# A change to a kernel

A Trainium2 kernel in raw Bass. Each change is traced through the code before it is run; then its result is given, and at the end why.

## The inputs

From the reference program:

~~~python
kernel_name = 'mk_adj_ffn_d4_adj_r2_1c8ece'
~~~

The reference program's inputs, by name, type and shape:

~~~text
x: float32 [8, 1024, 128]
adj: int32 [8, 1024, 1024]
L0_gnn_W: float32 [256, 128]
L0_gnn_b: float32 [128]
L0_ffn_sW1: float32 [128, 128]
L0_ffn_sb1: float32 [128]
L0_ffn_sW2: float32 [128, 128]
L0_ffn_sb2: float32 [128]
L0_ffn_sW3: float32 [128, 128]
L0_ffn_sb3: float32 [128]
L0_ffn_eW1: float32 [4, 128, 128]
L0_ffn_eb1: float32 [4, 128]
L0_ffn_eW2: float32 [4, 128, 64]
L0_ffn_eb2: float32 [4, 64]
L0_ffn_eW3: float32 [4, 64, 128]
L0_ffn_eb3: float32 [4, 128]
L0_ffn_gW: float32 [128, 4]
L0_ffn_gb: float32 [4]
L1_gnn_W_msg: float32 [128, 128]
L1_gnn_W_upd: float32 [128, 128]
L1_gnn_bias: float32 [128]
L1_ffn_W_in: float32 [128, 644]
L1_ffn_conv_w: float32 [384, 4]
L1_ffn_conv_b: float32 [384]
L1_ffn_dt_bias: float32 [4]
L1_ffn_A_log: float32 [4]
L1_ffn_D: float32 [4]
L1_ffn_norm_w: float32 [256]
L1_ffn_W_out: float32 [256, 128]
L1_ffn_W_lin: float32 [128, 128]
L1_ffn_b_lin: float32 [128]
L2_gnn_Wq: float32 [128, 128]
L2_gnn_bq: float32 [128]
L2_gnn_Wk: float32 [128, 128]
L2_gnn_bk: float32 [128]
L2_gnn_Wv: float32 [128, 128]
L2_gnn_bv: float32 [128]
L2_gnn_Wo: float32 [128, 128]
L2_gnn_bo: float32 [128]
L2_gnn_gamma: float32 [128]
L2_gnn_beta: float32 [128]
L2_ffn_ln1_w: float32 [128]
L2_ffn_ln2_w: float32 [128]
L2_ffn_wq: float32 [128, 128]
L2_ffn_wk: float32 [64, 128]
L2_ffn_wv: float32 [64, 128]
L2_ffn_wo: float32 [128, 128]
L2_ffn_router_w: float32 [8, 128]
L2_ffn_w1: float32 [8, 341, 128]
L2_ffn_w2: float32 [8, 128, 341]
L2_ffn_w3: float32 [8, 341, 128]
L3_gnn_W: float32 [128, 128]
L3_gnn_b: float32 [128]
L3_gnn_a: float32 [4, 64]
L3_ffn_Wr: float32 [128, 8]
L3_ffn_br: float32 [8]
L3_ffn_ln_g: float32 [8, 128]
L3_ffn_ln_b: float32 [8, 128]
L3_ffn_W1: float32 [8, 128, 512]
L3_ffn_b1: float32 [8, 512]
L3_ffn_W2: float32 [8, 512, 128]
L3_ffn_b2: float32 [8, 128]
~~~

## The kernel

This version passes the check below. Parts that the changes do not touch are left out, as marked.

~~~python
from collections import namedtuple
from contextlib import ExitStack, contextmanager
import numpy as np
import concourse.bass as bass
from concourse import mybir
F32 = mybir.dt.float32
BF16 = mybir.dt.bfloat16
I32 = mybir.dt.int32
U32 = mybir.dt.uint32
ALU = mybir.AluOpType
ACT = mybir.ActivationFunctionType
AX_X = mybir.AxisListType.X
P = 128
GRAPHS, NODES, CH = 8, 1024, 128
TILES = NODES // P
HALVES, HALF = 2, 512
NEIGH = 25
SLOTS = 32
HEADS, HD = 4, 32
# ... lines 20 to 24 left out
HID_CHUNKS = [(0, 128), (128, 128), (256, HID - 256)]
L3_HID = 512
M_HEADS, M_HD, M_STATE, M_CONV = 4, 64, 64, 4
# ... lines 28 to 36 left out
COLS = [
# ... lines 38 to 54 left out
def offsets(table):
    at, out = 0, {}
# ... lines 57 to 87 left out
def norm_vector(v, K, N, src, dst, eps, rms=False):
    link = linker(v, N.chain)
    for t in range(TILES):
        last = v.bn_stats(K.stats[:, t, :], src[:, t, :])
    link(last)
    for t in range(TILES):
        last = v.bn_aggr(K.mv[:, t, :], K.stats[:, t, :])
# ... lines 95 to 116 left out
        last = pe.transpose(K.ps[:, banks[t // 4], (t % 4) * P:(t % 4 + 1) * P], src[:, t, :], K.ident)
        if t % 4 == 3:
            last.then_inc(done, 1)
def turn_scalar(act, K, dst, banks, turned, done, scale=None):
    for h in range(HALVES):
        act.wait_ge(turned, h + 1)
        out = dst[:, h * HALF:(h + 1) * HALF]
        if scale is None:
            act.activation(out, K.ps[:, banks[h], :], ACT.Copy).then_inc(done, 1)
        else:
            act.activation(out, K.ps[:, banks[h], :], ACT.Copy, scale=scale).then_inc(done, 1)
# ... lines 128 to 141 left out
        last = pe.matmul(K.ps[:, 6, t * 8:t * 8 + experts], K.xnT[:, t * P:(t + 1) * P], w, start=True, stop=True)
    last.then_inc(R.logits, 1)
def router_vector(v, K, R, experts, bias, mode):
# ... lines 145 to 156 left out
    v.tensor_tensor(lg, lg, over(K.r1[:, :]), ALU.subtract).then_inc(R.shifted, 1)
# ... lines 158 to 162 left out
        last = v.max(K.top[:, t, :], K.prob[:, t, :])
    link(last)
    for t in range(TILES):
        last = v.max_index(K.topi[:, t, :], K.top[:, t, :], K.prob[:, t, :])
    link(last)
    link(v.tensor_copy(K.topf[:, :, :], K.topi[:, :, 0:2]))
    first, second = K.top[:, :, 0], K.top[:, :, 1]
    if mode == "softmax":
        v.tensor_tensor(K.r1[:, :], second, first, ALU.subtract).then_inc(R.shifted, 1)
# ... lines 172 to 190 left out
def router_scalar(act, K, R, experts, mode):
    act.wait_ge(R.shifted, 1)
    lg = K.logit[:, :, 0:experts]
    act.activation(lg, lg, ACT.Exp).then_inc(R.exps, 1)
    if mode == "softmax":
        act.wait_ge(R.shifted, 2)
        act.activation(K.r1[:, :], K.r1[:, :], ACT.Exp).then_inc(R.exps, 1)
def gates_tensor(pe, K, R):
    pe.wait_ge(R.gate, 1)
    for t in range(TILES):
        last = pe.transpose(K.ps[0:8, 6 + t // 4, (t % 4) * P:(t % 4 + 1) * P], K.gate[:, t, :], K.ident)
    last.then_inc(R.turned, 1)
def gates_scalar(act, K, R):
    act.wait_ge(R.turned, 1)
    for h in range(HALVES):
        act.activation(K.gateT[:, h * HALF:(h + 1) * HALF], K.ps[0:8, 6 + h, :], ACT.Copy).then_inc(R.gateT, 1)
# ... lines 207 to 212 left out
def spread_gate_scalar(act, K, R, n):
# ... lines 214 to 216 left out
    act.activation(K.wb[:, n % 2, :], K.ps[:, 7, :], ACT.Copy).then_inc(R.spread_out, 1)
def norm_sems(sem, layer):
    return named_sems(sem, f"{layer}_norm", ("chain", "var", "std", "xn", "turned", "xT"))
# ... lines 220 to 226 left out
        last = v.bn_stats(K.g_stats[:, t, :], K.xg[:, t, :])
    link(last)
    for t in range(TILES):
        last = v.bn_aggr(K.g_mv[:, t, :], K.g_stats[:, t, :])
# ... lines 231 to 250 left out
def next_index_vector(v, K, G, t, link):
# ... lines 252 to 258 left out
    link(v.tensor_scalar(K.idx[:, t, :], K.first[:, :], -1.0, float(NODES), ALU.mult, ALU.add))
    link(v.tensor_scalar(K.floor[:, t:t + 1], K.first[:, NEIGH:NEIGH + 1], 0.0, -3.0e38, ALU.is_gt, ALU.mult))
# ... lines 261 to 273 left out
def layer0_gnn(nc, K, sem, g):
    N = norm_sems(sem, "pool")
    x_in, agg_turned, aggT_ready = sem("x_in"), sem("agg_turned"), sem("aggT_ready")
    mixed, chain = sem("pool_mixed"), sem("pool_chain")
    with ExitStack() as c:
        aggT = c.enter_context(nc.sbuf_tensor("aggT", [P, NODES], F32))
        tmp = c.enter_context(nc.sbuf_tensor("pool_tmp", [P, HALVES, HALF], F32))
        with nc.Block() as block:
# ... lines 282 to 285 left out
            def _(v):
                v.wait_ge(x_in, 16)
                norm_vector(v, K, N, K.x, K.xn, LN_EPS)
                link = linker(v, chain)
                for h in range(HALVES):
# ... lines 291 to 293 left out
                    link(v.tensor_tensor(th, K.ps[:, 4 + h, :].rearrange("p (t c) -> p t c", t=4),
                                         K.row("l0_b").unsqueeze(1).to_broadcast((P, 4, CH)), ALU.add))
                    v.scalar_tensor_tensor(out=xh, in0=th, scalar=0.0, in1=xh, op0=ALU.max, op1=ALU.add)
            @block.scalar
            def _(act):
                norm_scalar(act, K, N)
                turn_scalar(act, K, aggT, (2, 3), agg_turned, aggT_ready)
                turn_scalar(act, K, K.xnT, (0, 1), N.turned, N.xT)
            @block.tensor
            def _(pe):
                turn_tensor(pe, K, K.agg, (2, 3), None, agg_turned)
                turn_tensor(pe, K, K.xn, (0, 1), N.xn, N.turned)
# ... lines 306 to 314 left out
def layer0_ffn(nc, K, sem, g):
# ... lines 316 to 318 left out
    chain, turned_back = sem("mlp_chain"), sem("mlp_turned_back")
# ... lines 320 to 322 left out
    with ExitStack() as c:
# ... lines 324 to 328 left out
        with nc.Block() as block:
# ... lines 330 to 344 left out
            def _(pe):
                turn_tensor(pe, K, K.xn, (4, 5), N.xn, N.turned)
# ... lines 347 to 381 left out
                turn_back_tensor(pe, K, accT, (0, 1), chain, (J - HALVES - 1, J - HALVES), turned_back)
            @block.scalar
            def _(act):
                norm_scalar(act, K, N)
                turn_scalar(act, K, K.xnT, (4, 5), N.turned, N.xT)
# ... lines 387 to 410 left out
            def _(v):
                norm_vector(v, K, N, K.x, K.xn, LN_EPS)
                router_vector(v, K, R, L0_E, K.row("gb"), "softmax")
                link = linker(v, chain)
# ... lines 415 to 428 left out
def layer1_gnn(nc, K, sem, g):
# ... lines 430 to 432 left out
    chain, summed, act_done, turned_back = (sem(n) for n in ("mean_chain", "mean_summed", "mean_act",
                                                             "mean_turned_back"))
    with ExitStack() as c:
        parts = [c.enter_context(nc.sbuf_tensor(f"mean_part{i}", [P, TILES * CH], BF16)) for i in range(3)]
# ... lines 437 to 439 left out
        with nc.Block() as block:
            @block.tensor
            def _(pe):
                turn_tensor(pe, K, K.xn, (0, 1), N.xn, N.turned)
# ... lines 444 to 459 left out
                for h in range(HALVES):
                    for i in range(3):
                        for t in range(TILES):
                            last = pe.matmul(K.ps[:, 6 + h, :], parts[i][:, t * CH:(t + 1) * CH],
# ... lines 464 to 468 left out
            def _(act):
                norm_scalar(act, K, N)
                turn_scalar(act, K, K.xnT, (0, 1), N.turned, N.xT)
# ... lines 472 to 476 left out
            def _(v):
                norm_vector(v, K, N, K.x, K.xn, LN_EPS)
                link = linker(v, chain)
# ... lines 480 to 500 left out
def layer1_ffn(nc, K, sem, g):
# ... lines 502 to 508 left out
    with ExitStack() as c:
# ... lines 510 to 518 left out
        A = sb("A", [P, M_HEADS])
# ... lines 520 to 540 left out
        with nc.Block() as block:
            @block.tensor
            def _(pe):
                turn_tensor(pe, K, K.xn, (0, 1), N.xn, N.turned)
# ... lines 545 to 549 left out
                for i, (name, part, rows) in enumerate(CONVS):
                    for h in range(HALVES):
# ... lines 552 to 554 left out
                        pe.matmul(K.ps[0:rows, 2 + n % 4, :], K.w("W_" + name)[:, part * 128:part * 128 + rows],
# ... lines 556 to 570 left out
                for t in range(TILES):
                    cols = slice(t * P, (t + 1) * P)
# ... lines 573 to 576 left out
                    for i in range(2):
                        pe.transpose(K.ps[:, 2, i * P:(i + 1) * P], cv[i][:, cols], K.ident)
                    pe.transpose(K.ps[:, 3, 0:M_STATE], cv[2][0:M_STATE, cols], K.ident[0:M_STATE, 0:M_STATE]
                                 ).then_inc(S.tok_ps, 1)
                    pe.matmul(K.ps[:, 0, 0:P], cv[2][0:M_STATE, cols], cv[3][0:M_STATE, cols],
# ... lines 582 to 593 left out
                    if t >= 1:
                        pe.wait_ge(S.off, t)
                        pe.wait_ge(S.y, t)
                        pe.matmul(K.ps[:, 6, 0:M_INNER], cv[3][0:M_STATE, cols], state[:, (t - 1) % 2, :],
# ... lines 598 to 603 left out
                for i in range(2):
                    for h in range(HALVES):
                        for q in range(4):
                            t = 4 * h + q
                            pe.wait_ge(S.yn, t + 1)
                            last = pe.transpose(K.ps[:, 2 * i + h, q * P:(q + 1) * P],
                                                yall[:, t, i * P:(i + 1) * P], K.ident)
# ... lines 611 to 625 left out
            def _(act):
                norm_scalar(act, K, N)
                act.activation(A[:, :], K.row("A_log"), ACT.Exp).then_inc(S.dt_exp, 1)
                turn_scalar(act, K, K.xnT, (0, 1), N.turned, N.xT)
                act.wait_ge(S.dt_chain, 2)
                act.activation(sp_t[1][:, :], sp_t[1][:, :], ACT.Exp, scale=-1.0).then_inc(S.dt_exp, 1)
                for i, (name, part, rows) in enumerate(CONVS):
                    if i >= 2:
                        act.wait_ge(S.conv_done, i - 1)
                    for h in range(HALVES):
                        n = HALVES * i + h
                        act.wait_ge(S.conv_ps, n + 1)
                        at = M_CONV - 1 + h * HALF
                        if n == 0:
                            act.wait_ge(S.padded, 1)
                        act.activation(pre[i % 2][0:rows, at:at + HALF], K.ps[0:rows, 2 + n % 4, :], ACT.Copy
# ... lines 642 to 646 left out
                for i, (name, part, rows) in enumerate(CONVS):
# ... lines 648 to 652 left out
                for t in range(TILES):
# ... lines 654 to 659 left out
                    act.activation(xtok[:, b, :], K.ps[:, 2, 0:M_INNER], ACT.Copy).then_inc(S.tok, 1)
                    act.activation(btok[:, b, :], K.ps[:, 3, 0:M_STATE], ACT.Copy).then_inc(S.tok, 1)
# ... lines 662 to 668 left out
                for i in range(2):
                    for h in range(HALVES):
                        act.wait_ge(S.yT_ps, 2 * i + h + 1)
                        act.activation(cv[i][:, h * HALF:(h + 1) * HALF], K.ps[:, 2 * i + h, :], ACT.Copy,
                                       scale=K.col("norm_w")[:, i:i + 1]).then_inc(S.yT, 1)
                for h in range(HALVES):
                    act.wait_ge(S.out_ps, h + 1)
                    act.activation(outT[:, h * HALF:(h + 1) * HALF], K.ps[:, 4 + h, :], ACT.Copy
# ... lines 677 to 700 left out
            def _(v):
# ... lines 702 to 725 left out
                for i, (name, part, rows) in enumerate(CONVS):
                    taps = K.col("conv_" + name)[0:rows, part * M_CONV:(part + 1) * M_CONV]
                    out = cv[i][0:rows, :]
                    v.wait_ge(S.conv_in, HALVES * (i + 1))
                    clink(v.tensor_scalar(out, pre[i % 2][0:rows, 0:NODES], taps[:, 0:1],
                                          K.col("convb_" + name)[0:rows, part:part + 1], ALU.mult, ALU.add))
# ... lines 732 to 787 left out
                for h in range(HALVES):
                    v.wait_ge(S.lin_ps, h + 1)
                    xh = K.x[:, 4 * h:4 * h + 4, :]
# ... lines 791 to 797 stand in the diff
    if n >= 2:
        pe.wait_ge(A.shifted, n - 1)
    rows = slice(h * HD, (h + 1) * HD)
    for at in range(0, width, HALF):
        n_cols = min(HALF, width - at)
# ... lines 803 to 826 stand in the diff
    each = [min(HALVES, -(-widths[m // HEADS] // HALF)) for m in range(n + 1)]
    return sum(each[:n]) + min(half + 1, each[n])
def attend_copy(engine, copy, K, A, n, half, probsT, width, widths):
    engine.wait_ge(A.turned, turned_count(widths, n, half))
# ... lines 831 to 837 stand in the diff
    o_turned, oT_ready, mixed, chain = sem("att_o_turned"), sem("att_oT"), sem("att_mixed"), sem("att_chain2")
    UNITS = TILES * HEADS
    widths = [NODES] * TILES
    scale = float(np.float32(HD) ** np.float32(-0.5))
    with ExitStack() as c:
# ... lines 843 to 845 left out
        val = sb("v", [P, TILES, CH])
        shifted = sb("shifted", [P, 2, NODES])
        probs = sb("probs", [P, 2, NODES])
        probsT = sb("probsT", [P, 2, NODES])
        top, ntop, total = sb("top", [P, UNITS]), sb("ntop", [P, UNITS]), sb("total", [P, UNITS])
        rtotal = sb("rtotal", [P, UNITS])
        out = sb("out", [P, TILES, CH])
        outT = sb("outT", [P, NODES])
        with nc.Block() as block:
            @block.tensor
            def _(pe):
                turn_tensor(pe, K, K.xn, (0, 1), N.xn, N.turned)
# ... lines 858 to 862 left out
                for t in range(TILES):
                    last = pe.matmul(K.ps[:, 6 + t // 4, (t % 4) * P:(t % 4 + 1) * P], K.xnT[:, t * P:(t + 1) * P],
                                     K.w("Wv"), start=True, stop=True)
# ... lines 866 to 877 stand in the diff
                    for q in range(4):
                        t = 4 * h + q
                        last = pe.matmul(K.ps[:, 2 + h, q * P:(q + 1) * P], outT[:, t * P:(t + 1) * P], K.w("Wo"),
# ... lines 881 to 883 left out
            def _(act):
                norm_scalar(act, K, N)
                turn_scalar(act, K, K.xnT, (0, 1), N.turned, N.xT)
# ... lines 887 to 891 left out
                for n in range(UNITS + 1):
                    if n < UNITS:
                        act.wait_ge(A.top, n + 1)
                        if n >= 2:
                            act.wait_ge(A.turned, HALVES * (n - 1))
                        act.activation(probs[:, n % 2, :], shifted[:, n % 2, :], ACT.Exp, bias=ntop[:, n:n + 1],
                                       scale=scale, accum_out=total[:, n:n + 1]).then_inc(A.probs, 1)
                    if n >= 1:
                        attend_copy(act, lambda o, i: act.activation(o, i, ACT.Copy), K, A, n - 1, 0, probsT,
                                    NODES, widths)
# ... lines 902 to 904 left out
            def _(v):
                norm_vector(v, K, N, K.x, K.xn, LN_EPS)
                v.wait_ge(qkv_ps, 5)
                v.tensor_tensor(val[:, :, :], K.ps[:, 6:8, :].rearrange("p b (t c) -> p (b t) c", c=CH),
                                K.row("bv").unsqueeze(1).to_broadcast((P, TILES, CH)), ALU.add).then_inc(v_ready, 1)
                link = linker(v, A.chain)
                def normalise(t):
# ... lines 912 to 921 stand in the diff
                        if n >= 2:
                            v.wait_ge(A.probs, n - 1)
                        b = 2 * (n % 2)
                        v.tensor_tensor_reduce(shifted[:, n % 2, :], K.ps[:, b:b + 2, :].rearrange("p b n -> p (b n)"),
                                               K.masked[:, t, :], 1.0, MASKED * 4, ALU.add, ALU.max,
# ... lines 927 to 936 stand in the diff
                    link2(v.tensor_tensor(K.xn[:, 4 * h:4 * h + 4, :],
                                          K.ps[:, 2 + h, :].rearrange("p (t c) -> p t c", t=4),
                                          K.row("bo").unsqueeze(1).to_broadcast((P, 4, CH)), ALU.add))
                norm_vector(v, K, N2, K.xn, out, LN_EPS)
                v.wait_ge(N2.xn, TILES)
                every = (P, TILES, CH)
# ... lines 943 to 947 left out
def layer2_att(nc, K, sem, g):
    N, A, N2 = norm_sems(sem, "rot"), attend_sems(sem, "rot"), norm_sems(sem, "rot_rms")
    qkv_ps, rotated, v_ready, trig_in = sem("rot_qkv_ps"), sem("rot_qk"), sem("rot_v"), sem("rot_trig")
    o_turned, oT_ready, mixed, chain = sem("rot_o_turned"), sem("rot_oT"), sem("rot_mixed"), sem("rot_chain2")
    rope_chain = sem("rot_rope")
    UNITS = TILES * HEADS
    widths = [(t + 1) * P for t in range(TILES)]
    scale = float(1.0 / np.sqrt(np.float32(HD)))
    with ExitStack() as c:
# ... lines 957 to 961 left out
        val = sb("v", [P, TILES, 64])
        shifted = sb("shifted", [P, 2, NODES])
        probs = sb("probs", [P, 2, NODES])
        probsT = sb("probsT", [P, 2, NODES])
        top, ntop, total = sb("top", [P, UNITS]), sb("ntop", [P, UNITS]), sb("total", [P, UNITS])
        rtotal = sb("rtotal", [P, UNITS])
        out = sb("out", [P, TILES, CH])
        outT = sb("outT", [P, NODES])
        with nc.Block() as block:
# ... lines 971 to 974 left out
            def _(pe):
                turn_tensor(pe, K, out, (0, 1), N2.xn, N2.turned)
# ... lines 977 to 983 left out
                for t in range(TILES):
                    last = pe.matmul(K.ps[:, 6, t * 64:(t + 1) * 64], hT[:, t * P:(t + 1) * P], K.w("wv"),
                                     start=True, stop=True)
# ... lines 987 to 999 stand in the diff
                    for q in range(4):
                        t = 4 * h + q
                        last = pe.matmul(K.ps[:, 2 + h, q * P:(q + 1) * P], outT[:, t * P:(t + 1) * P], K.w("wo"),
# ... lines 1003 to 1005 left out
            def _(act):
                norm_scalar(act, K, N)
                norm_scalar(act, K, N2)
                turn_scalar(act, K, hT, (0, 1), N2.turned, N2.xT, scale=K.col("ln1"))
                act.wait_ge(qkv_ps, 4 * HALVES + 1)
                act.activation(val[:, :, :], K.ps[:, 6, :].rearrange("p (t c) -> p t c", c=64), ACT.Copy
                               ).then_inc(v_ready, 1)
                for n in range(UNITS + 1):
                    if n < UNITS:
                        width = widths[n // HEADS]
                        act.wait_ge(A.top, n + 1)
                        if n >= 2:
                            act.wait_ge(A.turned, turned_count(widths, n - 2, 1))
                        act.activation(probs[:, n % 2, 0:width], shifted[:, n % 2, 0:width], ACT.Exp,
                                       bias=ntop[:, n:n + 1], scale=scale, accum_out=total[:, n:n + 1]
                                       ).then_inc(A.probs, 1)
                    if n >= 1:
                        attend_copy(act, lambda o, i: act.activation(o, i, ACT.Copy), K, A, n - 1, 0, probsT,
                                    widths[(n - 1) // HEADS], widths)
                turn_scalar(act, K, outT, (0, 1), o_turned, oT_ready)
            @block.vector
            def _(v):
# ... lines 1028 to 1032 left out
                for h in range(HALVES):
                    cols = slice(h * HALF, (h + 1) * HALF)
                    for i, dst in enumerate((qT, kT)):
                        v.wait_ge(qkv_ps, 4 * h + 2 * i + 2)
                        v.tensor_tensor(tmp[:, :], K.ps[:, 3 + 2 * i, :], trig[:, 1, cols], ALU.mult)
                        rlink(v.tensor_tensor(dst[:, cols], K.ps[:, 2 + 2 * i, :], trig[:, 0, cols], ALU.mult))
                        v.tensor_tensor(dst[:, cols], dst[:, cols], tmp[:, :], ALU.add).then_inc(rotated, 1)
                        v.wait_ge(rotated, 2 * h + i + 1)
                link = linker(v, A.chain)
                def normalise(t):
# ... lines 1043 to 1052 stand in the diff
                        v.wait_ge(A.scores, n + 1)
                        if n >= 2:
                            v.wait_ge(A.probs, n - 1)
                        b = 2 * (n % 2)
                        v.tensor_tensor_reduce(shifted[:, n % 2, 0:width],
                                               K.ps[:, b:b + 2, :].rearrange("p b n -> p (b n)")[:, 0:width],
                                               K.causal[:, NODES - width:NODES], 1.0, MASKED * 4, ALU.add, ALU.max,
# ... lines 1060 to 1073 stand in the diff
                    xh = K.xn[:, 4 * h:4 * h + 4, :]
                    link2(v.tensor_tensor(xh, xh, K.ps[:, 2 + h, :].rearrange("p (t c) -> p t c", t=4), ALU.add))
                v.tensor_tensor(K.x[:, :, :], K.x[:, :, :], K.xn[:, :, :], ALU.add)
def layer2_moe(nc, K, sem, g, g_next, G):
    N, R = norm_sems(sem, "glu"), router_sems(sem, "glu")
    w_in, a_ps, b_ps, silu, hid, y_ps = (sem(f"glu_{n}") for n in ("w_in", "a_ps", "b_ps", "silu", "hid", "y_ps"))
    chain, index_chain, turned_back = sem("glu_chain"), sem("glu_index"), sem("glu_turned_back")
    jobs = [(e, h) for e in range(L2_E) for h in range(HALVES)]
    J, C = len(jobs), len(HID_CHUNKS)
    with ExitStack() as c:
# ... lines 1084 to 1086 left out
        rms = c.enter_context(nc.sbuf_tensor("glu_rms", [P, TILES, CH], F32))
        accT = c.enter_context(nc.sbuf_tensor("glu_accT", [P, NODES], F32))
        tmp = c.enter_context(nc.sbuf_tensor("glu_tmp", [P, HALF], F32))
        with nc.Block() as block:
# ... lines 1091 to 1103 left out
            def _(pe):
                turn_tensor(pe, K, rms, (4, 5), N.xn, N.turned)
                pe.wait_ge(N.xT, HALVES)
                router_tensor(pe, K, R, K.w("router"), L2_E)
                def up(n, m):
                    e, h = jobs[n]
                    at, wide = HID_CHUNKS[m]
                    i = n * C + m
                    pe.wait_ge(w_in, 16 * (e + 1))
                    for off, base, done in ((0, 0, a_ps), (HID, 2, b_ps)):
                        if i >= 2:
                            pe.wait_ge(hid, i - 1)
                        pe.matmul(K.ps[0:wide, base + i % 2, :], w[:, e % 2, off + at:off + at + wide],
                                  K.xnT[:, h * HALF:(h + 1) * HALF], start=True, stop=True).then_inc(done, 1)
                def down(n):
# ... lines 1119 to 1125 left out
                    for m, (at, wide) in enumerate(HID_CHUNKS):
# ... lines 1127 to 1135 left out
                turn_back_tensor(pe, K, accT, (0, 1), chain, (J - 1, J), turned_back)
            @block.scalar
            def _(act):
                norm_scalar(act, K, N)
                turn_scalar(act, K, K.xnT, (4, 5), N.turned, N.xT, scale=K.col("ln2"))
# ... lines 1141 to 1156 left out
            def _(v):
                norm_vector(v, K, N, K.xn, rms, RMS_EPS, rms=True)
                router_vector(v, K, R, L2_E, None, "floor")
                link, ilink = linker(v, chain), linker(v, index_chain)
                v.memset(accT[:, :], 0.0).then_inc(R.chain, 1)
# ... lines 1162 to 1187 left out
def layer3_gnn(nc, K, sem, g, G):
    N, A = norm_sems(sem, "gat"), attend_sems(sem, "gat")
    names = ("h_ps", "hT", "val", "src_ps", "src", "dst_w", "dst_ps", "dst", "first", "both", "pool_chain", "logit")
    S = named_sems(sem, "gat", names)
    UNITS = TILES * HEADS
    widths = [NODES] * TILES
    AUG = HD + 1
    with ExitStack() as c:
# ... lines 1196 to 1198 left out
        val = sb("v", [P, TILES, HEADS, AUG])
        dstw = sb("dstw", [P, HEADS, P])
        dst = sb("dst", [P, HEADS, NODES])
        src = sb("src", [P, UNITS])
        shifted = sb("shifted", [P, 2, NODES])
        steep = sb("steep", [P, NODES])
        flat = sb("flat", [P, NODES])
        probs = sb("probs", [P, 2, NODES])
        probsT = sb("probsT", [P, 2, NODES])
        top, z, topv = sb("top", [P, UNITS]), sb("z", [P, UNITS]), sb("topv", [P, UNITS])
        b1, b2 = sb("b1", [P, UNITS]), sb("b2", [P, UNITS])
        rtotal = sb("rtotal", [P, HEADS])
        res = sb("res", [P, CH])
        with nc.Block() as block:
# ... lines 1213 to 1217 left out
            def _(pe):
                turn_tensor(pe, K, K.xn, (0, 1), N.xn, N.turned)
# ... lines 1220 to 1233 left out
                for h in range(HEADS):
                    for q in range(HALVES):
                        n = HALVES * h + q
                        if n >= 4:
                            pe.wait_ge(S.dst, n - 3)
                        pe.matmul(K.ps[:, n % 4, :], dstw[:, h, :], hT[:, q * HALF:(q + 1) * HALF],
# ... lines 1240 to 1247 stand in the diff
                turn_scalar(act, K, K.xnT, (0, 1), N.turned, N.xT)
                for h in range(HALVES):
                    act.wait_ge(S.h_ps, h + 1)
                    act.activation(hT[:, h * HALF:(h + 1) * HALF], K.ps[:, 2 + h, :], ACT.Identity,
                                   bias=K.col("gat_b")).then_inc(S.hT, 1)
                for n in range(HALVES * HEADS):
# ... lines 1254 to 1260 stand in the diff
                            act.wait_ge(A.probs, n)
# ... lines 1262 to 1270 stand in the diff
                for h in range(HEADS):
                    last = v.tensor_scalar(dstw[:, h, :], K.ones, K.col("a_dst")[:, h:h + 1], None, ALU.mult)
                last.then_inc(S.dst_w, 1)
                v.memset(val[:, :, :, HD:AUG], 1.0).then_inc(S.val, 1)
                v.wait_ge(S.h_ps, HALVES + 1)
                for b in range(HALVES):
                    last = v.tensor_tensor(val[:, 4 * b:4 * b + 4, :, 0:HD],
                                           K.ps[:, 4 + b, :].rearrange("p (t h d) -> p t h d", t=4, d=HD),
                                           K.row("gat_brow").rearrange("p (h d) -> p h d", d=HD).unsqueeze(1)
                                           .to_broadcast((P, 4, HEADS, HD)), ALU.add)
                last.then_inc(S.val, 1)
                v.wait_ge(S.src_ps, 1)
                v.tensor_copy(src[:, :], K.ps[:, 6, 0:UNITS]).then_inc(S.src, 1)
                v.wait_ge(S.src, 1)
# ... lines 1285 to 1291 stand in the diff
                                    ).then_inc(A.normed, 1)
                    v.wait_ge(A.normed, t + 1)
                    link(v.tensor_tensor(K.x[:, t, :], K.x[:, t, :], res[:, :], ALU.add))
                def first(n):
                    t, h = n // HEADS, n % HEADS
                    if h == 0 and t == 0:
                        v.wait_ge(S.dst, HALVES * HEADS)
                    if n >= 2:
                        v.wait_ge(S.both, n - 1)
                    col = slice(n, n + 1)
                    v.tensor_tensor_reduce(shifted[:, n % 2, :], dst[:, h, :], K.masked[:, t, :], 1.0, MASKED * 4,
                                           ALU.add, ALU.max, top[:, col]).then_inc(A.shifted, 1)
                    v.wait_ge(A.shifted, n + 1)
                    link(v.tensor_tensor(z[:, col], top[:, col], src[:, col], ALU.add))
                    link(v.scalar_tensor_tensor(out=topv[:, col], in0=z[:, col], scalar=0.2, in1=z[:, col],
                                                op0=ALU.mult, op1=ALU.max))
                    v.tensor_tensor(b1[:, col], src[:, col], topv[:, col], ALU.subtract)
# ... lines 1309 to 1326 stand in the diff
def layer3_ffn(nc, K, sem, g, G):
    N, N2, R = norm_sems(sem, "gel"), norm_sems(sem, "gel_in"), router_sems(sem, "gel")
    w_in, up_ps, hid, y_ps, xe = (sem(f"gel_{n}") for n in ("w_in", "up_ps", "hid", "y_ps", "xe"))
    chain, pool_chain, turned_back, out_ready, out_done = (sem(f"gel_{n}") for n in (
        "chain", "pool", "turned_back", "out_ready", "out_done"))
    jobs = [(e, h) for e in range(L3_E) for h in range(HALVES)]
    J, C = len(jobs), L3_HID // P
    with ExitStack() as c:
        w = c.enter_context(nc.sbuf_tensor("gel_w", [P, 2, EXP3], F32))
        hidden = c.enter_context(nc.sbuf_tensor("gel_hid", [P, 2, C, HALF], F32))
        xt2 = c.enter_context(nc.sbuf_tensor("gel_xt2", [P, TILES, CH], F32))
# ... lines 1338 to 1341 left out
        with nc.Block() as block:
# ... lines 1343 to 1358 left out
            def _(pe):
                turn_tensor(pe, K, K.xn, (4, 5), N.xn, N.turned)
                pe.wait_ge(N.xT, HALVES)
                router_tensor(pe, K, R, K.w("Wr"), L3_E)
                turn_tensor(pe, K, xt2, (0, 1), N2.xn, N2.turned)
# ... lines 1364 to 1391 left out
                turn_back_tensor(pe, K, accT, (0, 1), chain, (J - 1, J), turned_back)
            @block.scalar
            def _(act):
                norm_scalar(act, K, N)
                turn_scalar(act, K, K.xnT, (4, 5), N.turned, N.xT)
                norm_scalar(act, K, N2)
                turn_scalar(act, K, x2T, (0, 1), N2.turned, N2.xT)
# ... lines 1399 to 1425 left out
            def _(v):
# ... lines 1427 to 1430 left out
                link, glink = linker(v, chain), linker(v, pool_chain)
                v.memset(accT[:, :], 0.0).then_inc(R.chain, 1)
# ... lines 1433 to 1443 left out
                v.engine_nop().then_inc(out_ready, 1)
def prologue(nc, K, sem, G):
    loaded, made = sem("loaded"), sem("made")
    chain, pool_chain = sem("start_chain"), sem("start_pool")
    with nc.Block() as block:
# ... lines 1449 to 1466 left out
        def _(v):
# ... lines 1468 to 1472 left out
            link = linker(v, chain)
            link(v.tensor_tensor(K.causal32[:, :], K.le, K.ident, ALU.subtract))
# ... lines 1475 to 1478 left out
            v.engine_nop().then_inc(made, 1)
# ... lines 1480 to 1486 left out
def program(nc, d_x, d_adj, d_weights, d_cols, d_rowvecs, d_consts, d_trig, d_exp2, d_exp3, d_out,
            graphs=GRAPHS):
    K = Memory()
    K.d_x, K.d_adj, K.d_weights, K.d_cols, K.d_rowvecs = d_x, d_adj, d_weights, d_cols, d_rowvecs
    K.d_consts, K.d_trig, K.d_exp2, K.d_exp3, K.d_out = d_consts, d_trig, d_exp2, d_exp3, d_out
    K.d_rows = nc.dram_tensor("normalised_rows", (NODES + 1, CH), F32, kind="Internal").ap()
    with ExitStack() as c:
        def sb(name, shape, dt=F32):
            return c.enter_context(nc.sbuf_tensor(name, shape, dt))
        K.ps = c.enter_context(nc.psum_tensor("banks", [P, 8, HALF], F32))
        K.x, K.xn, K.xnT = sb("x", [P, TILES, CH]), sb("xn", [P, TILES, CH]), sb("xnT", [P, NODES])
        K.adj, K.masked = sb("adj", [P, TILES, NODES], BF16), sb("masked", [P, TILES, NODES], BF16)
        K.w_all, K.c_all = sb("weights", [P, sizes(WEIGHTS)]), sb("cols", [P, sizes(COLS)])
        K.r_all, K.consts = sb("rowvecs", [P, sizes(ROWS)]), sb("consts", [P, sizes(CONSTS)])
        K.ones32 = sb("ones32", [P, P])
        K.ones_bf = sb("ones_bf", [P, P], BF16)
        K.causal, K.causal32 = sb("causal", [P, NODES], BF16), sb("causal32", [P, P])
        K.zero_row = sb("zero_row", [1, CH])
        K.stats, K.mv = sb("stats", [P, TILES, 6]), sb("mv", [P, TILES, 2])
        K.veps, K.std, K.rstd, K.nsq = (sb(n, [P, TILES]) for n in ("veps", "std", "rstd", "nsq"))
        K.prob, K.top, K.gate, K.gate2, K.logit = (sb(n, [P, TILES, 8]) for n in ("prob", "top", "gate", "gate2",
                                                                                 "logit"))
        K.topi, K.topf = sb("topi", [P, TILES, 8], U32), sb("topf", [P, TILES, 2])
        K.r1, K.r2, K.w1, K.w2 = (sb(n, [P, TILES]) for n in ("r1", "r2", "w1", "w2"))
        K.gateT = sb("gateT", [8, NODES])
        K.wb = sb("wb", [P, 2, HALF])
        K.xg, K.agg = sb("xg", [P, TILES, CH]), sb("agg", [P, TILES, CH])
        K.g_stats, K.g_mv = sb("g_stats", [P, TILES, 6]), sb("g_mv", [P, TILES, 2])
        K.g_veps, K.g_std, K.g_rstd = (sb(n, [P, TILES]) for n in ("g_veps", "g_std", "g_rstd"))
        K.adj_next, K.ranks = sb("adj_next", [P, NODES], I32), sb("ranks", [P, NODES])
        K.first, K.floor = sb("first", [P, SLOTS]), sb("floor", [P, TILES])
        K.idx = sb("idx", [P, TILES, SLOTS], U32)
        K.neigh, K.aggraw = sb("neigh", [P, 2, NEIGH, CH]), sb("aggraw", [P, CH])
        def named(tensor, table):
            at = offsets(table)[0]
            return lambda name: tensor[:, at[name][0]:at[name][0] + at[name][1]]
        K.w, K.col, K.row = named(K.w_all, WEIGHTS), named(K.c_all, COLS), named(K.r_all, ROWS)
        const = named(K.consts, CONSTS)
        K.ident, K.le, K.gt = const("ident"), const("le"), const("gt")
        K.onehot = const("onehot")[0:8, :]
        K.ones = K.ones32[:, :]
# ... lines 1528 to 1543 left out
def laid_out(i):
    f = np.float32
    def pack(table, parts, rows):
        cols = []
        for name, n in table:
# ... lines 1549 to 1552 left out
            cols.append(out)
        return np.concatenate(cols, 1)
    w_in = i["L1_ffn_W_in"]
    zx = [0, M_INNER, 2 * M_INNER, 2 * M_INNER + M_STATE, 2 * M_INNER + 2 * M_STATE, w_in.shape[1]]
    half = HD // 2
    def rotated(w):
        h = w.reshape(-1, 2, half, CH)
        return np.concatenate([h[:, 1:], h[:, :1]], 1).reshape(w.shape)
    wk = np.repeat(i["L2_ffn_wk"].reshape(2, 1, HD, CH), 2, 1).reshape(CH, CH)
    parts = {
        "l0_top": i["L0_gnn_W"][:CH], "l0_bot": i["L0_gnn_W"][CH:],
# ... lines 1564 to 1569 left out
        "W_out": i["L1_ffn_W_out"].reshape(2, CH, CH).transpose(1, 0, 2), "W_lin": i["L1_ffn_W_lin"],
# ... lines 1571 to 1578 left out
    a_src, a_dst = np.zeros((CH, HEADS), f), np.zeros((CH, HEADS), f)
    for h in range(HEADS):
        a_src[h * HD:(h + 1) * HD, h] = a[h, :HD]
        a_dst[h * HD:(h + 1) * HD, h] = a[h, HD:]
    one = lambda v: v.reshape(-1, 1)
    cols = pack(COLS, {
        "sb1": one(i["L0_ffn_sb1"]), "sb2": one(i["L0_ffn_sb2"]), "sb3": one(i["L0_ffn_sb3"]),
        "eb1": i["L0_ffn_eb1"].T, "eb2": i["L0_ffn_eb2"].T, "eb3": i["L0_ffn_eb3"].T, "gnn_bias": one(i["L1_gnn_bias"]),
        "conv_xh": conv_w[:M_INNER].reshape(2, CH, M_CONV).transpose(1, 0, 2),
        "conv_B": conv_w[M_INNER:M_INNER + M_STATE], "conv_C": conv_w[M_INNER + M_STATE:],
        "convb_xh": conv_b[:M_INNER].reshape(2, CH).T, "convb_B": one(conv_b[M_INNER:M_INNER + M_STATE]),
        "convb_C": one(conv_b[M_INNER + M_STATE:]), "norm_w": i["L1_ffn_norm_w"].reshape(2, CH).T,
# ... lines 1591 to 1593 left out
        "b1": i["L3_ffn_b1"].reshape(L3_E, 4, CH).transpose(2, 0, 1), "b2": i["L3_ffn_b2"].T,
# ... lines 1595 to 1606 left out
    consts = pack(CONSTS, {"ident": np.eye(P, dtype=f), "le": (k[:, None] <= k).astype(f),
                           "gt": (k[:, None] > k).astype(f), "onehot": onehot}, P)
    inv = 1.0 / 10000.0 ** (np.arange(0, HD, 2, dtype=f) / HD)
    angle = np.outer(np.arange(NODES, dtype=f), inv)
    angle = np.concatenate([angle, angle], -1).T
    sign = np.where(np.arange(HD) < half, -1.0, 1.0).astype(f)[:, None]
    trig = np.concatenate([np.tile(np.cos(angle), (HEADS, 1)), np.tile(np.sin(angle) * sign, (HEADS, 1))], 1)
    trig = trig.astype(f)
    w2 = np.zeros((L2_E, 3 * P, CH), f)
    w2[:, :HID] = i["L2_ffn_w2"].transpose(0, 2, 1)
    exp2 = np.concatenate([i["L2_ffn_w1"].transpose(0, 2, 1), i["L2_ffn_w3"].transpose(0, 2, 1),
                           w2.reshape(L2_E, 3, P, CH).transpose(0, 2, 1, 3).reshape(L2_E, P, 3 * CH)], 2)
    exp3 = np.concatenate([i["L3_ffn_W1"],
                           i["L3_ffn_W2"].reshape(L3_E, 4, P, CH).transpose(0, 2, 1, 3).reshape(L3_E, P, 4 * CH)], 2)
    return {"x": i["x"], "adj": i["adj"], "weights": weights, "cols": cols, "rowvecs": rows, "consts": consts,
            "trig": trig, "exp2": exp2, "exp3": exp3}
def declare(nc, arrays):
    args = [nc.dram_tensor(f"in_{name}", a.shape, mybir.dt.from_np(a.dtype), kind="ExternalInput").ap()
            for name, a in arrays.items()]
    out = nc.dram_tensor("out", (GRAPHS, NODES, CH), F32, kind="ExternalOutput").ap()
# ... lines 1627 to 1635 left out
~~~

## The check

Each version is built for the chip and then run in the instruction-level simulator with its race detector on. The run must end, and the outputs must be finite and agree with the reference within bounds. A version can fail by a data race, a semaphore race, a deadlock, NaN or inf, wrong values, a read of memory that it has not written, or a refusal by the build. The simulator fills memory that was never written with NaN and refuses most reads of bytes that still belong to an earlier tile. The race detector takes semaphore waits and drains, with what follows from them, as order. Queue order serves between TensorE's matmuls and transposes, except in the row-tile case below; on another engine it does not order a compute instruction's write after an earlier compute instruction's read, whatever the distance. It also counts as data races, when nothing orders them, two engines on one PSUM bank and 32-partition quadrant, reads included; two matmuls from different row tiles of one tiling mode into one bank and quadrant; and two Pool instructions in which different Q7 cores both read or both write the same 16 partitions, the cores being counted from each operand's start partition. A wait on an engine's compute instruction covers its earlier compute instructions. Most reads of SBUF or PSUM bytes last written under another tensor's name are refused, padding included.

## Change 1, to the kernel above

~~~diff
--- before.py
+++ after.py
@@ -791,7 +791,7 @@
                     dlink2(v.tensor_tensor(xh, xh, K.ps[:, h, :].rearrange("p (t c) -> p t c", t=4), ALU.add))
                     dlink2(v.tensor_tensor(xh, xh, K.row("b_lin").unsqueeze(1).to_broadcast((P, 4, CH)), ALU.add))
 def attend_sems(sem, layer):
-    names = ("scores", "shifted", "top", "probs", "turned", "copied", "out", "normed", "chain")
+    names = ("scores", "shifted", "top", "probs", "turned", "copied0", "copied1", "out", "normed", "chain")
     return named_sems(sem, f"{layer}_att", names)
 def attend_scores_tensor(pe, K, A, n, qT, kT, width):
     t, h = n // HEADS, n % HEADS
@@ -803,24 +803,25 @@
         last = pe.matmul(K.ps[:, 2 * (n % 2) + at // HALF, 0:n_cols], qT[rows, t * P:(t + 1) * P],
                          kT[rows, at:at + n_cols], start=True, stop=True)
     last.then_inc(A.scores, 1)
-def attend_values_tensor(pe, K, A, n, probs, probsT, values, width, last_col):
-    t, h = n // HEADS, n % HEADS
+def attend_turn_tensor(pe, K, A, n, probs, width):
     pe.wait_ge(A.probs, n + 1)
     if n >= 1:
-        pe.wait_ge(A.copied, 2 * n)
+        pe.wait_ge(A.copied0, n)
+        pe.wait_ge(A.copied1, n)
+    for at in range(0, width, HALF):
+        for j in range(at // P, min(at + HALF, width) // P):
+            last = pe.transpose(K.ps[:, 4 + at // HALF, (j % 4) * P:(j % 4 + 1) * P],
+                                probs[:, n % 2, j * P:(j + 1) * P], K.ident)
+        last.then_inc(A.turned, 1)
+def attend_values_tensor(pe, K, A, n, probsT, values, width, last_col):
+    t, h = n // HEADS, n % HEADS
+    if h == 0 and t >= 2:
+        pe.wait_ge(A.normed, t - 1)
+    pe.wait_ge(A.copied0, n + 1)
+    pe.wait_ge(A.copied1, n + 1)
     blocks = width // P
-    for hb in range(HALVES):
-        part = range(4 * hb, min(4 * hb + 4, blocks))
-        for j in part:
-            last = pe.transpose(K.ps[:, 4 + hb, (j % 4) * P:(j % 4 + 1) * P], probs[:, n % 2, j * P:(j + 1) * P],
-                                K.ident)
-        if len(part):
-            last.then_inc(A.turned, 1)
-    if h == 0 and t >= 1:
-        pe.wait_ge(A.normed, t)
-    pe.wait_ge(A.copied, 2 * n + 2)
     for j in range(blocks):
-        last = pe.matmul(K.ps[:, 6, h * last_col:(h + 1) * last_col], probsT[:, n % 2, j * P:(j + 1) * P],
+        last = pe.matmul(K.ps[:, 6 + t % 2, h * last_col:(h + 1) * last_col], probsT[:, n % 2, j * P:(j + 1) * P],
                          values(j, h), start=(j == 0), stop=(j == blocks - 1))
     last.then_inc(A.out, 1)
 def turned_count(widths, n, half):
@@ -831,7 +832,7 @@
     if n >= 2:
         engine.wait_ge(A.out, n - 1)
     cols = min(HALF, width - half * HALF)
-    copy(probsT[:, n % 2, half * HALF:half * HALF + cols], K.ps[:, 4 + half, 0:cols]).then_inc(A.copied, 1)
+    copy(probsT[:, n % 2, half * HALF:half * HALF + cols], K.ps[:, 4 + half, 0:cols]).then_inc((A.copied0, A.copied1)[half], 1)
 def layer2_gnn(nc, K, sem, g):
     N, A, N2 = norm_sems(sem, "att"), attend_sems(sem, "att"), norm_sems(sem, "att_out")
     qkv_ps, qk_ready, v_ready = sem("att_qkv_ps"), sem("att_qk"), sem("att_v")
@@ -866,12 +867,14 @@
                 last.then_inc(qkv_ps, 1)
                 pe.wait_ge(qk_ready, 2 * HALVES)
                 pe.wait_ge(v_ready, 1)
-                for n in range(UNITS + 1):
+                for n in range(UNITS + 3):
                     if n < UNITS:
                         attend_scores_tensor(pe, K, A, n, qT, kT, NODES)
-                    if n >= 1:
-                        attend_values_tensor(pe, K, A, n - 1, probs, probsT,
-                                             lambda j, h: val[:, j, h * HD:(h + 1) * HD], NODES, HD)
+                    if 2 <= n < UNITS + 2:
+                        attend_turn_tensor(pe, K, A, n - 2, probs, NODES)
+                    if n >= 3:
+                        attend_values_tensor(pe, K, A, n - 3, probsT, lambda j, h: val[:, j, h * HD:(h + 1) * HD],
+                                             NODES, HD)
                 turn_tensor(pe, K, out, (0, 1), A.normed, o_turned)
                 for h in range(HALVES):
                     pe.wait_ge(oT_ready, h + 1)
@@ -912,10 +915,10 @@
                     v.wait_ge(A.out, HEADS * (t + 1))
                     link(v.reciprocal(rtotal[:, HEADS * t:HEADS * (t + 1)], total[:, HEADS * t:HEADS * (t + 1)]))
                     v.tensor_tensor(out[:, t, :].rearrange("p (h d) -> p h d", d=HD),
-                                    K.ps[:, 6, 0:CH].rearrange("p (h d) -> p h d", d=HD),
+                                    K.ps[:, 6 + t % 2, 0:CH].rearrange("p (h d) -> p h d", d=HD),
                                     rtotal[:, HEADS * t:HEADS * (t + 1)].unsqueeze(2).to_broadcast((P, HEADS, HD)),
                                     ALU.mult).then_inc(A.normed, 1)
-                for n in range(UNITS + 2):
+                for n in range(UNITS + 4):
                     if n < UNITS:
                         t, h = n // HEADS, n % HEADS
                         v.wait_ge(A.scores, n + 1)
@@ -927,10 +930,10 @@
                                                top[:, n:n + 1]).then_inc(A.shifted, 1)
                         v.wait_ge(A.shifted, n + 1)
                         v.tensor_scalar(ntop[:, n:n + 1], top[:, n:n + 1], -scale, None, ALU.mult).then_inc(A.top, 1)
-                    if 1 <= n <= UNITS:
-                        attend_copy(v, v.tensor_copy, K, A, n - 1, 1, probsT, NODES, widths)
-                    if n >= 2 and (n - 2) % HEADS == HEADS - 1:
-                        normalise((n - 2) // HEADS)
+                    if 2 <= n < UNITS + 2:
+                        attend_copy(v, v.tensor_copy, K, A, n - 2, 1, probsT, NODES, widths)
+                    if n >= 4 and (n - 4) % HEADS == HEADS - 1:
+                        normalise((n - 4) // HEADS)
                 link2 = linker(v, chain)
                 for h in range(HALVES):
                     v.wait_ge(mixed, h + 1)
@@ -987,13 +990,15 @@
                 last.then_inc(qkv_ps, 1)
                 pe.wait_ge(rotated, 2 * HALVES)
                 pe.wait_ge(v_ready, 1)
-                for n in range(UNITS + 1):
+                for n in range(UNITS + 3):
                     if n < UNITS:
                         attend_scores_tensor(pe, K, A, n, qT, kT, widths[n // HEADS])
-                    if n >= 1:
-                        attend_values_tensor(pe, K, A, n - 1, probs, probsT,
+                    if 2 <= n < UNITS + 2:
+                        attend_turn_tensor(pe, K, A, n - 2, probs, widths[(n - 2) // HEADS])
+                    if n >= 3:
+                        attend_values_tensor(pe, K, A, n - 3, probsT,
                                              lambda j, h: val[:, j, (h // 2) * HD:(h // 2 + 1) * HD],
-                                             widths[(n - 1) // HEADS], HD)
+                                             widths[(n - 3) // HEADS], HD)
                 turn_tensor(pe, K, out, (0, 1), A.normed, o_turned)
                 for h in range(HALVES):
                     pe.wait_ge(oT_ready, h + 1)
@@ -1043,10 +1048,10 @@
                     v.wait_ge(A.out, HEADS * (t + 1))
                     link(v.reciprocal(rtotal[:, HEADS * t:HEADS * (t + 1)], total[:, HEADS * t:HEADS * (t + 1)]))
                     v.tensor_tensor(out[:, t, :].rearrange("p (h d) -> p h d", d=HD),
-                                    K.ps[:, 6, 0:CH].rearrange("p (h d) -> p h d", d=HD),
+                                    K.ps[:, 6 + t % 2, 0:CH].rearrange("p (h d) -> p h d", d=HD),
                                     rtotal[:, HEADS * t:HEADS * (t + 1)].unsqueeze(2).to_broadcast((P, HEADS, HD)),
                                     ALU.mult).then_inc(A.normed, 1)
-                for n in range(UNITS + 2):
+                for n in range(UNITS + 4):
                     if n < UNITS:
                         t, h = n // HEADS, n % HEADS
                         width = widths[t]
@@ -1060,14 +1065,14 @@
                                                top[:, n:n + 1]).then_inc(A.shifted, 1)
                         v.wait_ge(A.shifted, n + 1)
                         v.tensor_scalar(ntop[:, n:n + 1], top[:, n:n + 1], -scale, None, ALU.mult).then_inc(A.top, 1)
-                    if 1 <= n <= UNITS:
-                        m = n - 1
+                    if 2 <= n < UNITS + 2:
+                        m = n - 2
                         if widths[m // HEADS] > HALF:
                             attend_copy(v, v.tensor_copy, K, A, m, 1, probsT, widths[m // HEADS], widths)
                         else:
-                            v.engine_nop().then_inc(A.copied, 1)
-                    if n >= 2 and (n - 2) % HEADS == HEADS - 1:
-                        normalise((n - 2) // HEADS)
+                            v.engine_nop().then_inc(A.copied1, 1)
+                    if n >= 4 and (n - 4) % HEADS == HEADS - 1:
+                        normalise((n - 4) // HEADS)
                 link2 = linker(v, chain)
                 for h in range(HALVES):
                     v.wait_ge(mixed, h + 1)
@@ -1240,8 +1245,11 @@
                                   start=True, stop=True).then_inc(S.dst_ps, 1)
                 pe.wait_ge(S.val, 2)
                 pe.wait_ge(S.src, 1)
-                for n in range(UNITS):
-                    attend_values_tensor(pe, K, A, n, probs, probsT, lambda j, h: val[:, j, h, :], NODES, AUG)
+                for n in range(UNITS + 1):
+                    if n < UNITS:
+                        attend_turn_tensor(pe, K, A, n, probs, NODES)
+                    if n >= 1:
+                        attend_values_tensor(pe, K, A, n - 1, probsT, lambda j, h: val[:, j, h, :], NODES, AUG)
             @block.scalar
             def _(act):
                 norm_scalar(act, K, N)
@@ -1254,7 +1262,11 @@
                     act.wait_ge(S.dst_ps, n + 1)
                     act.activation(dst[:, n // 2, (n % 2) * HALF:(n % 2 + 1) * HALF], K.ps[:, n % 4, :], ACT.Copy
                                    ).then_inc(S.dst, 1)
-                for n in range(UNITS + 1):
+                for n in range(UNITS + 2):
+                    if n >= 2:
+                        for half in range(HALVES):
+                            attend_copy(act, lambda o, i: act.activation(o, i, ACT.Copy), K, A, n - 2, half, probsT,
+                                        NODES, widths)
                     if n < UNITS:
                         act.wait_ge(A.top, n + 1)
                         if n >= 1:
@@ -1262,9 +1274,6 @@
                         act.activation(steep[:, :], shifted[:, n % 2, :], ACT.Exp, bias=b1[:, n:n + 1])
                         act.activation(flat[:, :], shifted[:, n % 2, :], ACT.Exp, bias=b2[:, n:n + 1], scale=0.2
                                        ).then_inc(S.both, 1)
-                    if n >= 1:
-                        attend_copy(act, lambda o, i: act.activation(o, i, ACT.Copy), K, A, n - 1, 0, probsT,
-                                    NODES, widths)
             @block.vector
             def _(v):
                 norm_vector(v, K, N, K.x, K.xn, LN_EPS)
@@ -1285,7 +1294,7 @@
                 link, glink = linker(v, A.chain), linker(v, S.pool_chain)
                 def normalise(t):
                     v.wait_ge(A.out, HEADS * (t + 1))
-                    o = K.ps[:, 6, 0:HEADS * AUG].rearrange("p (h d) -> p h d", d=AUG)
+                    o = K.ps[:, 6 + t % 2, 0:HEADS * AUG].rearrange("p (h d) -> p h d", d=AUG)
                     link(v.reciprocal(rtotal[:, :], o[:, :, HD]))
                     v.tensor_tensor(res[:, :].rearrange("p (h d) -> p h d", d=HD), o[:, :, 0:HD],
                                     rtotal[:, :].unsqueeze(2).to_broadcast((P, HEADS, HD)), ALU.mult
@@ -1309,18 +1318,17 @@
                     v.scalar_tensor_tensor(out=b2[:, col], in0=src[:, col], scalar=0.2, in1=topv[:, col],
                                            op0=ALU.mult, op1=ALU.subtract).then_inc(A.top, 1)
                 first(0)
-                for n in range(UNITS + 2):
-                    if n + 1 < UNITS:
-                        first(n + 1)
+                first(1)
+                for n in range(UNITS + 4):
                     if n < UNITS:
                         v.wait_ge(S.both, n + 1)
                         if n >= 2:
                             v.wait_ge(A.turned, HALVES * (n - 1))
                         v.tensor_tensor(probs[:, n % 2, :], steep[:, :], flat[:, :], ALU.max).then_inc(A.probs, 1)
-                    if 1 <= n <= UNITS:
-                        attend_copy(v, v.tensor_copy, K, A, n - 1, 1, probsT, NODES, widths)
-                    if n >= 2 and (n - 2) % HEADS == HEADS - 1:
-                        t = (n - 2) // HEADS
+                    if n + 2 < UNITS:
+                        first(n + 2)
+                    if n >= 4 and (n - 4) % HEADS == HEADS - 1:
+                        t = (n - 4) // HEADS
                         normalise(t)
                         if t % 2 == 1:
                             pool_max_vector(v, K, G, t // 2, glink)
~~~

### Trace

1. The diff in order.
 - `attend_sems`: `copied` becomes `copied0` and `copied1`.
 - `attend_values_tensor` splits. `attend_turn_tensor` transposes into PSUM banks 4 and 5. The values part accumulates in bank `6 + t % 2` and waits for `normed >= t - 1` only from t=2.
 - `attend_copy` increments the semaphore of its half.
 - `layer2_gnn` tensor: turns lag scores by 2, values by 3. Vector: half-1 copies lag 2, `normalise` lags 4 and reads bank `6 + t % 2`.
 - `layer2_att`: the same, with causal widths and an `engine_nop` on `copied1`.
 - `layer3_gnn`: turn(n) precedes values(n-1). Scalar makes both copies of unit n-2 before the exponentials of n. Vector runs `first` two units ahead and drops its copy.

2. Semaphore names. `attend_turn_tensor` waits on both new names, `attend_values_tensor` on both, and the nop uses `A.copied1`. No printed line keeps `A.copied`. In layers 2, scalar owns `copied0` and vector `copied1`; in layer 3 scalar owns both. Each count therefore rises on one engine in queue order, up to 32. There is one semaphore more per attention layer. The allocator and the total are in left-out lines, so the distance to the limit cannot be formed.

3. Can layer 2 deadlock at the start? PE trip 0 issues scores(0), trip 1 scores(1), trip 2 scores(2) after `shifted >= 1`, then turn(0) after `probs >= 1`. Scalar trip 0 gives probs 1. Scalar trip 1 gives probs 2, then copies half 0 of unit 0 on `turned >= 1`. Vector trip 2 needs `scores >= 3` and `probs >= 1`, then copies half 1 on `turned >= 2`. PE trip 3 issues scores(3) after `shifted >= 2`, turn(1) after `probs >= 2` and both copied at 1, then values(0). All needs are met by earlier trips.

4. Layer 2, middle trip n=12. PE: scores(12) needs `shifted >= 11`, from vector trip 10. turn(10) needs `probs >= 11` (scalar trip 10), `copied0 >= 10` (scalar trip 10, unit 9) and `copied1 >= 10` (vector trip 11, unit 9). values(9) needs both at 10. Scalar trip 12 waits for `turned >= 22`, which is turn(10), then for turn(11) half 0 and `out >= 10`, which is values(9) in PE trip 12. Vector trip 12 copies unit 10 on `turned >= 22` and `out >= 9`, then tests (12-4)%4=0, so there is no normalise. PE trip 13 needs `copied1 >= 11`, given by vector trip 12. The circle advances.

5. Layer 2, last trips. PE trip 33 turns unit 31 and values 30; trip 34 values 31. Scalar ends at n=32 with copy 31. Vector trip 33 copies half 1 of unit 31, trip 35 normalises t=7 on `out >= 32`. No waited count exceeds 32 units.

6. Does values of tile t overwrite a bank that `normalise` still reads? Unit 4t, h==0, waits for `normed >= t-1`, so normalise(t-2), the last reader of the same bank, is finished. For t=2 that is normed 1, normalise(0), bank 6. normalise(t-2) sits in vector trip 4t-1, while PE reaches values(4t) in trip 4t+3, so no cycle. While tile t accumulates, normalise(t-1) reads the other bank. Within one bank, heads use disjoint columns and one group finishes before the next starts; the Trainium skill's PSUM page has a start clear bits rather than data, so finished heads survive.

7. Is bank 7 free at t=1, which has no normed wait? In `layer2_gnn` the reader of `K.ps[:, 6:8, :]` increments `v_ready`, and PE waits for it. In `layer2_att`, printed lines use banks 2 to 6 for projections. In `layer3_gnn`, dst takes 0 to 3, val 4 and 5, src 6. Nothing in the block conflicts with bank 7.

8. Reuse of probs and probsT. exp(n) waits for turn(n-2), the reader of its probs slot. The copy of unit m waits for `out >= m-1`, so values(m-2) has left slot m%2. values(m) waits for both halves at m+1. Banks 4 and 5 are rewritten only after both copies of m-1. Scores use banks 0 to 3 behind `shifted >= n-1`.

9. Causal widths. At width 128 the turn loop runs once, j=0, one increment. At 640 it runs for at=0 (j 0 to 3) and at=512 (j=4), two increments. `turned_count` gives min(2, ceil(width/512)), which matches. For units 0 to 15 the nop raises `copied1` with no turned wait. Could that free something early? Bank 5 and probsT half 1 are unused there, and values(m) still waits for `copied0 >= m+1`. Unit 16 makes the first real half-1 copy, on its own turned count.

10. Layer 3 by hand. Scalar trip 0: top 1, both 1. Vector: first(0), first(1), max(0) gives probs 1, first(2) on `both >= 1`. PE turn(0). Scalar trip 1 waits for `probs >= 1`, gives both 2; vector max(1) gives probs 2. Scalar trip 2 copies unit 0 on turned 1 and 2, then needs top 3, already made in vector trip 0, and probs 2. PE turn(1) needs `probs >= 2` and copied 1, then values(0). Vector trip 2 needs both 3 and turned 2.
 Middle, scalar trip 12: copy(10) needs turned 22 and `out >= 9`; values(8) is PE trip 9, behind copied 9 from scalar trip 10. Top 13 comes from vector trip 10.
 Last: scalar trip 33 copies unit 31, PE trip 32 runs values(31), vector trip 35 normalises t=7.

11. Single buffers in layer 3. `steep` and `flat` are rewritten after `probs >= n`, thus after max(n-1). `shifted` slot (n+2)%2 is rewritten by first(n+2) on `both >= n+1`, after flat(n) read it. `rtotal` and `res` are guarded by `normed >= t+1` and the link. `pool_max_vector` keeps its four calls in order with the same argument; its waits are left out, but no printed attention wait feeds its inputs.

12. After the loops, `turn_tensor(out, (0, 1), A.normed, ...)` writes banks 0 and 1. PE has by then passed `copied1 >= 32`, which covers vector's last score read. The totals read by normalise are ordered through probs, turn, values and `out`.

13. Weighing: every moved access has a closing wait and the three schedules advance to their last trips. The riskiest new access is the values matmul into bank `6 + t % 2` while `normalise` reads; `pe.wait_ge(A.normed, t - 1)` closes it. What remains open is the left-out semaphore allocation. The forecast is a pass.

Verdict before the run: it passes the check (chance of passing: 90 in 100).

### Result

The version passed the check.

## Why change 1 passed

A near version failed with a semaphore race:

~~~text
SemaphoreRace: DVE (I-4822) increments semaphore 105:rot_att_copied from 3 to 4 and is not ordered after PE (I-4024)'s wait for it >= 2, which can be met by Activation (I-4524) (incremented it to 2) and also by this update: on hardware the wait may pass after either.
~~~

From that version to this one:

~~~diff
--- before.py
+++ after.py
@@ -792,5 +792,5 @@
                     dlink2(v.tensor_tensor(xh, xh, K.row("b_lin").unsqueeze(1).to_broadcast((P, 4, CH)), ALU.add))
 def attend_sems(sem, layer):
-    names = ("scores", "shifted", "top", "probs", "turned", "copied", "out", "normed", "chain")
+    names = ("scores", "shifted", "top", "probs", "turned", "copied0", "copied1", "out", "normed", "chain")
     return named_sems(sem, f"{layer}_att", names)
 def attend_scores_tensor(pe, K, A, n, qT, kT, width):
@@ -807,5 +807,6 @@
     pe.wait_ge(A.probs, n + 1)
     if n >= 1:
-        pe.wait_ge(A.copied, 2 * n)
+        pe.wait_ge(A.copied0, n)
+        pe.wait_ge(A.copied1, n)
     for at in range(0, width, HALF):
         for j in range(at // P, min(at + HALF, width) // P):
@@ -817,5 +818,6 @@
     if h == 0 and t >= 2:
         pe.wait_ge(A.normed, t - 1)
-    pe.wait_ge(A.copied, 2 * n + 2)
+    pe.wait_ge(A.copied0, n + 1)
+    pe.wait_ge(A.copied1, n + 1)
     blocks = width // P
     for j in range(blocks):
@@ -831,5 +833,5 @@
         engine.wait_ge(A.out, n - 1)
     cols = min(HALF, width - half * HALF)
-    copy(probsT[:, n % 2, half * HALF:half * HALF + cols], K.ps[:, 4 + half, 0:cols]).then_inc(A.copied, 1)
+    copy(probsT[:, n % 2, half * HALF:half * HALF + cols], K.ps[:, 4 + half, 0:cols]).then_inc((A.copied0, A.copied1)[half], 1)
 def layer2_gnn(nc, K, sem, g):
     N, A, N2 = norm_sems(sem, "att"), attend_sems(sem, "att"), norm_sems(sem, "att_out")
@@ -1069,5 +1071,5 @@
                             attend_copy(v, v.tensor_copy, K, A, m, 1, probsT, widths[m // HEADS], widths)
                         else:
-                            v.engine_nop().then_inc(A.copied, 1)
+                            v.engine_nop().then_inc(A.copied1, 1)
                     if n >= 4 and (n - 4) % HEADS == HEADS - 1:
                         normalise((n - 4) // HEADS)
~~~

The risky place is the handshake on the copies of `probsT` in `layer2_att`. For units 0 to 15 (width at most 512) the vector engine does no copy and runs `engine_nop()` with no `A.turned` wait. The nop of unit 1 is in vector trip 3, after `scores >= 4` and `probs >= 2`. PE issues scores(3) before turn(1) in the same trip, so this nop may fire before PE's copied wait.

In the near version both engines raised `A.copied`, and PE waited `>= 2 * n`. The message names that wait at 2, met by Activation, and a DVE update not ordered after it, likely the nop of unit 1. Two nops could make 2 with unit 0's half-0 copy unfinished, so turn(1) could overwrite bank 4 early and values(0) could read `probsT` too soon (consequence not run).

Here `copied0` rises only on scalar in this layer and `copied1` only on vector, and `pe.wait_ge(A.copied0, n)` cannot be met by a nop. The deciding rule is the message's: an increment that the wait did not count, but by which it can also be met, must be ordered after the wait or after the increments that it counted.

The kernel before the change also shared `copied`. There the nop of unit n followed scores(n+1), which PE issued after its wait for 2n, so the lag protected it.

On a chip. No chip run of this version is shown, and a pass in the simulator leaves that open.

The trace in hindsight. The forecast was right. Step 2 decided it: `copied0` on scalar and `copied1` on vector in the layers 2, so "Each count therefore rises on one engine in queue order". Step 9 asked about the early nop and closed it with `copied0 >= m+1`.

Step 3 is false in "All needs are met by earlier trips": scalar trip 1 waits for `turned >= 1`, which turn(0) in PE trip 2 gives. The chain still advances, since PE trip 2 needs only `shifted >= 1` and `probs >= 1`.

The result settles the open doubt about semaphore allocation in left-out lines. Step 11 rested on left-out lines for `pool_max_vector`.

To carry over. When a change lets one engine run further ahead of a consumer, check every counter that two engines raise: whether a later increment, above all an `engine_nop()` without its own wait, can stand in for the missing one.
